# A change to a kernel

A Trainium2 kernel in raw Bass. Each change is traced through the code before it is run; then its result is given, and at the end why.

## The inputs

From the reference program:

~~~python
kernel_name = 'mk_macaron_d1_jaxref_r8_d86179'
_drawn_inputs = setup_inputs
def setup_inputs(seed: int=0):
    np.random.seed(seed)
    _w = jnp.asarray
    def _L0_attn_setup():
        import jax, jax.numpy as jnp
        import numpy as np
        import math
        D_MODEL, D_C, D_R, NH = (128, 128, 32, 16)
        HD = D_MODEL // NH
        B, T = (2, 256)
        def _rope_tables(T, d_R):
            inv_freq = 1.0 / 10000.0 ** (jnp.arange(0, d_R, 2, dtype=jnp.float32) / d_R)
            t = jnp.arange(T, dtype=jnp.float32)
            freqs = jnp.outer(t, inv_freq)
            return (jnp.cos(freqs), jnp.sin(freqs))
        def _rotary_apply(x, cos, sin):
            d = x.shape[-1]
            x1, x2 = (x[..., :d // 2], x[..., d // 2:])
            return jnp.concatenate([x1 * cos - x2 * sin, x2 * cos + x1 * sin], axis=-1)
        key = jax.random.key(seed)
        ks = jax.random.split(key, 8)
        s = lambda fan_in: 1.0 / math.sqrt(fan_in)
        return {'x': jax.random.normal(ks[0], (B, T, D_MODEL), jnp.float32), 'W_kv_down': jax.random.normal(ks[1], (D_MODEL, D_C), jnp.float32) * s(D_MODEL), 'W_k_up': jax.random.normal(ks[2], (D_C, D_MODEL), jnp.float32) * s(D_C), 'W_v_up': jax.random.normal(ks[3], (D_C, D_MODEL), jnp.float32) * s(D_C), 'W_q': jax.random.normal(ks[4], (D_MODEL, D_MODEL), jnp.float32) * s(D_MODEL), 'W_q_rope': jax.random.normal(ks[5], (D_MODEL, D_R), jnp.float32) * s(D_MODEL), 'W_k_rope': jax.random.normal(ks[6], (D_C, D_R), jnp.float32) * s(D_C), 'W_o': jax.random.normal(ks[7], (D_MODEL, D_MODEL), jnp.float32) * s(D_MODEL)}
    _L0_attn_in = _L0_attn_setup()
    def _L0_ffn_setup():
        import jax, jax.numpy as jnp
        import numpy as np
        TOP_K = 8
        NUM_EXPERTS = 32
        CAPACITY = 128
        key = jax.random.key(seed)
        k1, k2, k3, k4 = jax.random.split(key, 4)
        B, S, H, E, F = (2, 128, 128, NUM_EXPERTS, 96)
        return {'hidden_states': jax.random.normal(k1, (B, S, H), dtype=jnp.float32), 'gate_weight': jax.random.normal(k2, (E, H), dtype=jnp.float32) * 0.02, 'gate_up_proj': jax.random.normal(k3, (E, 2 * F, H), dtype=jnp.float32) * 0.02, 'down_proj': jax.random.normal(k4, (E, H, F), dtype=jnp.float32) * 0.02}
    _L0_ffn_in = _L0_ffn_setup()
    _d = {'L0_attn_x': _L0_attn_in['x'], 'L0_attn_W_kv_down': _L0_attn_in['W_kv_down'], 'L0_attn_W_k_up': _L0_attn_in['W_k_up'], 'L0_attn_W_v_up': _L0_attn_in['W_v_up'], 'L0_attn_W_q': _L0_attn_in['W_q'], 'L0_attn_W_q_rope': _L0_attn_in['W_q_rope'], 'L0_attn_W_k_rope': _L0_attn_in['W_k_rope'], 'L0_attn_W_o': _L0_attn_in['W_o'], 'L0_ffn_gate_weight': _L0_ffn_in['gate_weight'], 'L0_ffn_gate_up_proj': _L0_ffn_in['gate_up_proj'], 'L0_ffn_down_proj': _L0_ffn_in['down_proj']}
    _x0 = _d['L0_attn_x']
    _d['L0_attn_x'] = jax.random.normal(jax.random.fold_in(jax.random.key(seed), 1), (2, 1024, 128), dtype=_x0.dtype)
    del _x0
    return _d
def setup_inputs(seed=0):
    import zlib
    import numpy as np
    out = dict(_drawn_inputs(seed))
    spreads = {}
    factors = {'L0_ffn_gate_weight': 8.0, 'L0_ffn_gate_up_proj': 8.0, 'L0_ffn_down_proj': 8.0}
    for name, (base, spread) in spreads.items():
        noise = np.random.default_rng([zlib.crc32(name.encode()), seed]).standard_normal(out[name].shape)
        drawn = base * np.exp(spread * noise) if base else spread * noise
        out[name] = jnp.asarray(drawn.astype(out[name].dtype))
    for name, factor in factors.items():
        out[name] = (out[name] * factor).astype(out[name].dtype)
    return out
~~~

## The kernel

This version passes the check below. Parts that the changes do not touch are left out, as marked.

~~~python
from contextlib import ExitStack
import numpy as np
import concourse.bass as bass
from concourse import mybir
F32 = mybir.dt.float32
F32R = mybir.dt.float32r
BF16 = mybir.dt.bfloat16
ALU = mybir.AluOpType
ACT = mybir.ActivationFunctionType
AX = mybir.AxisListType
P = 128
B, T, D = 2, 1024, 128
N = B * T
NT = N // P
TB = T // P
NH, HD, DR = 16, 8, 32
E, F, TOPK, CAP = 32, 96, 8, 128
CE = 4
NCH = E // CE
BANK = 512
NPAIR = NH // 2
ROPE3 = 3 * DR
NOPE3 = 3 * HD
ROWS = ROPE3 + NOPE3
VW = 32
SCALE = 1.0 / float(np.sqrt(HD + DR))
EPS = 1e-5
UNROUTED = 4096.0
MASKED = -1e30
LOWEST = -3e38
TAKEN = -1e38
NG = 4
TG = NT // NG
LEAST = CAP * E // TOPK // P + 1
NEAR = (LEAST + 1) * P
RING = 2
WRING = 4
STILL = LEAST - 2
HALFQ = T // BANK
STEPS = [(0, 0), (0, 1), (1, 0), (0, 2), (1, 1), (0, 3), (1, 2), (1, 3), (1, 7), (1, 6), (1, 5), (1, 4)]
EARLY = max(n for n, (j, i) in enumerate(STEPS) if j == 0 or i < BANK // P)
OPENS = [min(n for n, (jj, _) in enumerate(STEPS) if jj == j) for j in range(T // BANK)]
CLOSES = [max(n for n, (jj, _) in enumerate(STEPS) if jj == j) for j in range(T // BANK)]
NS = len(STEPS)
DIAG = [n for n, (j, i) in enumerate(STEPS) if i * P >= j * BANK]
UNITS = []
# ... lines 47 to 51 left out
EARLYU = sum(1 for u in UNITS if u[0] < BANK // P)
NU = len(UNITS)
TURNED = EARLYU + 1
def column(b, t):
    return (t // BANK * B + b) * BANK + t % BANK
def piece(c):
    return slice(column(c // HALFQ, c % HALFQ * BANK), column(c // HALFQ, c % HALFQ * BANK) + BANK)
def place_of(m):
    return m if m < TURNED else m + 1
def unit_at(s):
    return s if s < TURNED else s - 1
SHARE = [4, 3, 4, 3, 4, 3, 4, 4, 3, 3, 3, 0]
LASTU = max(n for n in range(NS) if SHARE[n])
LATE = OPENS[1]
TH = BANK // P
BEFORE = [sum(SHARE[:n]) for n in range(NS + 1)]
NC = N // BANK
YORDER = (2, 3, 1, 0)
ORDER = ((0, 1, 2, 3), YORDER, (0, 1, 2, 3))
LBANK = ((2, 7), (6, 7))
PBANK = ((2, 3), (6, 5))
VALUES = [4 * NC + 2 + 4 * g for g in range(NG)]
NOPES = [(0, 0), (1, 0), (0, 2), (1, 2), (0, 1), (1, 1), (0, 3), (1, 3)]
ASM = [(side, c, h) for side in range(2) for h in range(2) for c in range(N // BANK)]
ASMBANK = ((2, 3, 4, 5), (0, 6, 7, 2), (3, 4, 5, 1), (0, 6, 7, 2))
NB = 6
BYDVE = [3] + [k for k in range(N // BANK, len(ASM)) if k % 4 >= 2]
def asm_outs(k):
    return k + 1 - sum(1 for v in BYDVE if v <= k), sum(1 for v in BYDVE if v <= k)
def build(nc, x_in, w_kv_down, w_k_up, w_v_up, w_q, w_q_rope, w_k_rope, w_o,
          gate_weight, gate_up_proj, down_proj, squares, cos3, sin3, iota, tokinfo, out):
    ctx = ExitStack()
    def sb(name, shape, dt=F32, stack=None):
        return (stack or ctx).enter_context(nc.sbuf_tensor(name, shape, dt))
    def sem(name):
        return ctx.enter_context(nc.semaphore(name))
    def flat(a):
        return a.rearrange("p a b -> p (a b)")
    def flat3(a):
        return a.rearrange("p a b c -> p (a b c)")
    def raw(a):
        return a.bitcast(F32)
    with ctx:
        guT_d = nc.dram_tensor("guT_d", [NCH, P, CE * 2 * F], F32).ap()
        dnT_d = nc.dram_tensor("dnT_d", [NCH, F, CE * D], F32).ap()
        kn_d = nc.dram_tensor("kn_d", [2, NH * HD, N], F32).ap()
        qn_d = nc.dram_tensor("qn_d", [2, NH * HD, N], F32).ap()
        x = sb("x", [P, NT, D])
        xn = sb("xn", [P, NT, D])
        xnT = sb("xnT", [D, N])
        sq = sb("sq", [P, 4, P])
        ident = sq[:, 0, :]
        identb = sb("identb", [P, P], BF16)
        beforeb = sb("beforeb", [P, P], BF16)
        maskQw = sb("maskQw", [P, 2 * P], BF16)
        maskQ = maskQw[:, P:2 * P]
        onesb = sb("onesb", [P, P], BF16)
        zerosb = sb("zerosb", [P, BANK], BF16)
        gate_n = sb("gate_n", [E, D])
        gateT = sb("gateT", [D, E])
        iota_s = sb("iota_s", [P, N])
        iotab = sb("iotab", [P, P], BF16)
        tokinfo_s = sb("tokinfo_s", [P, NT, 2])
        stats = sb("stats", [P, NT, 6])
        mv = sb("mv", [P, NT, 2])
        var = sb("var", [P, NT])
        sd = sb("sd", [P, NT])
        rstd = sb("rstd", [P, NT])
        wat = sb("wat", [P, 5, D])
        wrope = sb("wrope", [P, 2, DR])
        wswap = sb("wswap", [P, 2, DR])
        cs = sb("cs", [P, 2, BANK])
        spread = sb("spread", [P, 2, 2, ROPE3], F32R)
        choose = sb("choose", [P, 2, 2, 2, ROWS], F32R)
        onesf = sb("onesf", [P // 8, P])
        unit = sb("unit", [P, 1])
        spare = sb("spare", [P, 1])
        gus = [sb(f"gus{p}", [P, CE, 2, F]) for p in range(RING)]
        dns = [sb(f"dns{p}", [F, CE, D]) for p in range(RING)]
        moe = ExitStack()
        gus += [sb(f"gus{c}", [P, CE, 2, F], F32, moe) for c in range(RING, NCH)]
        dns += [sb(f"dns{c}", [F, CE, D], F32, moe) for c in range(RING, NCH)]
        xp = sb("xp", [P, NT, 3, D], BF16, moe)
        rem = [sb(f"rem{g}", [P, TG, D], F32, moe) for g in range(NG)]
        lg = sb("lg", [P, NT, E], F32, moe)
        ze = sb("ze", [P, NT, E + TOPK], F32, moe)
        pr = sb("pr", [P, NT, E], F32, moe)
        den = sb("den", [P, NT], F32, moe)
        rden = sb("rden", [P, NT], F32, moe)
# ... lines 141 to 170 left out
        V = sb("V", [P, NT, NH, HD], F32, att)
# ... lines 172 to 185 left out
        rb = sb("rb", [P, BANK], F32, pre)
        rh = [sb(f"rh{s}", [P, BANK], F32R, pre) for s in range(2)]
        rl = [sb(f"rl{s}", [P, BANK], F32R, pre) for s in range(2)]
        lh = [sb(f"lh{s}", [P, BANK], F32R, pre) for s in range(2)]
        ll = [sb(f"ll{s}", [P, BANK], F32R, pre) for s in range(2)]
        nw = [ra[0], ra[1], rb]
        pre.close()
        probs = [sb(f"probs{p}", [P, 4, BANK], F32, att) for p in range(RING)]
        oS = [sb(f"oS{j}", [P, BANK], F32, att) for j in range(2)]
        att.close()
        attn = xn
        ps = ctx.enter_context(nc.psum_tensor("ps", [P, 8, BANK], F32))
        x_in_s = [sem(f"x_in_s{g}") for g in range(NG)]
        gate_in, consts_in, iota_in, watt_in, cs_in = (sem(n) for n in ("gate_in", "consts_in", "iota_in", "watt_in", "cs_in"))
        bf_consts, memsets, rope_weights, unit_set = (sem(n) for n in ("bf_consts", "memsets", "rope_weights", "unit_set"))
        gate_turned, gate_copied = sem("gate_turned"), sem("gate_copied")
        nat_in = [sem(f"nat_in{p}") for p in range(WRING)]
        gu_turned, w_turned, w_copied = sem("gu_turned"), sem("w_turned"), sem("w_copied")
        w_stored = sem("w_stored")
        w_back = [sem(f"w_back{c}") for c in range(RING, NCH)]
        stat_done, moments, var_ready, sd_ready, rstd_ready, xn_ready = (
            sem(n) for n in ("stat_done", "moments", "var_ready", "sd_ready", "rstd_ready", "xn_ready"))
        turned, xnT_ready, logits_done = sem("turned"), sem("xnT_ready"), sem("logits_done")
        part0, rem1, part1, split_done = sem("part0"), sem("rem1"), sem("part1"), sem("split_done")
        lg_copied, soft, exp_done, weigh_step, pr_ready, info_step, info_ready, top8, replaced, routed, unrouted = (
            sem(n) for n in ("lg_copied", "soft", "exp_done", "weigh_step", "pr_ready", "info_step", "info_ready", "top8", "replaced",
                             "routed", "unrouted"))
        info_const, pos_done, posm_ready, act_step, nact_ready = (
            sem(n) for n in ("info_const", "pos_done", "posm_ready", "act_step", "nact_ready"))
        still_ready, hot_ready = sem("still_ready"), sem("hot_ready")
        placed_far = [sem(f"placed_far{k}") for k in range(2)]
        far_used = [sem(f"far_used{k}") for k in range(2)]
        gathered, indexed, bufT_ready, idx_ready, slot_step, slots_ready, gu_done, th_ready, silu_step, eo_done, eoh_ready, eol_ready = (
            sem(n) for n in ("gathered", "indexed", "bufT_ready", "idx_ready", "slot_step", "slots_ready", "gu_done", "th_ready",
                             "silu_step", "eo_done", "eoh_ready", "eol_ready"))
        placed, combined, y_closed, yT_ready, y_turned, added = (
            sem(n) for n in ("placed", "combined", "y_closed", "yT_ready", "y_turned", "added"))
        ckv_done, ckvT_ready, nope_done, nh_ready, nl_ready = (
            sem(n) for n in ("ckv_done", "ckvT_ready", "nope_done", "nh_ready", "nl_ready"))
        nw_ready = sem("nw_ready")
        nope_stored = [sem(f"nope_stored{u}") for u in range(2 * NC)]
        low_done, lowh_ready, lowl_ready, asm_done, asm_act, asm_dve = (
# ... lines 228 to 242 left out
        def ring_loop(e, step, first, last):
            with e.Fori(0, (last - first + 1) // RING) as i:
                for q in range(RING):
                    step(i * RING + (first + q), (first + q) % RING, i + (first + q) // RING)
# ... lines 247 to 251 left out
            def load_weights(c):
                if c >= WRING:
                    e.wait_ge(w_turned, c - WRING + 1)
                e.dma_start(wgn[c % WRING][:, :, :], gate_up_proj[c * CE:(c + 1) * CE].rearrange("e (s f) h -> f (e s) h", s=2)).then_inc(nat_in[c % WRING], 16)
                e.dma_start(wdn[c % WRING][:, :, :], down_proj[c * CE:(c + 1) * CE].rearrange("e h f -> h e f")).then_inc(nat_in[c % WRING], 16)
            def store_weights(c):
                e.wait_ge(w_copied, 2 * c + 4)
                e.dma_start(guT_d[c], flat3(gus[c][:, :, :, :])).then_inc(w_stored, 16)
                e.dma_start(dnT_d[c], flat(dns[c][:, :, :])).then_inc(w_stored, 16)
# ... lines 261 to 279 left out
            def store_nope(u):
                side, c = NOPES[u]
                dst, parts = ((qn_d, (nl[u % NB], nh[u % NB])), (kn_d, (nh[u % NB], nl[u % NB])))[side]
                e.wait_ge(nh_ready, u + 1)
                e.wait_ge(nl_ready, u + 1)
                for r, src in enumerate(parts):
                    e.dma_start(dst[r, :, piece(c)], raw(src[:, :])).then_inc(nope_stored[u], 16)
            def stage_shift(pair, p, j):
                e.wait_ge(shf_ready, 2 * pair + j + 2)
                for h in range(2):
                    e.dma_start(raw(Qst[p][h][ROWS:ROWS + 1, j * B * BANK:(j + 1) * B * BANK]), raw(shf[j][h * B * TH:(h + 1) * B * TH, :])).then_inc(shift_in[j][p], 16)
            def stage_pair(pair, p, part):
                for h in range(2):
                    rows = bass.ds((pair * 2 + h) * HD, HD)
                    cols = slice(part * B * BANK, (part + 1) * B * BANK)
                    mid = ROPE3 + HD
                    e.dma_start(raw(Kst[p][h][mid:ROWS, cols]), kn_d[:, rows, cols]).then_inc(stage_in[part][p], 16)
                    e.dma_start(raw(Qst[p][h][ROPE3:mid + HD, cols]), qn_d[:, rows, cols]).then_inc(stage_in[part][p], 16)
                    e.dma_start(raw(Kst[p][h][ROPE3:mid, cols]), kn_d[0, rows, cols]).then_inc(stage_in[part][p], 16)
                    e.dma_start(raw(Qst[p][h][mid + HD:ROWS, cols]), qn_d[1, rows, cols]).then_inc(stage_in[part][p], 16)
            def pair_step(pair, p, half):
                stage_shift(pair + 1, 1 - p, 0)
                e.wait_ge(scores_done, pair * 2 * NS + 2 * EARLY + 2)
                stage_pair(pair + RING, p, 0)
                stage_shift(pair + 1, 1 - p, 1)
                e.wait_ge(scores_done, (pair + 1) * 2 * NS)
                stage_pair(pair + RING, p, 1)
# ... lines 307 to 327 left out
        def _(e):
# ... lines 329 to 348 left out
            def split(k):
                for q in range(2):
                    e.tensor_copy(info[:, q, :, :], tokinfo_s[:, :, q:q + 1].broadcast_to([P, NT, E])).then_inc(info_const, 1)
                for g in range(NG):
                    u = k * NG + g
                    t = slice(g * TG, (g + 1) * TG)
                    e.wait_ge(part1, u + 1)
                    e.tensor_tensor(xp[:, t, 2, :], rem[g][:, :, :], xp[:, t, 1, :], ALU.subtract).then_inc(split_done, 1)
            e.wait_ge(iota_in, 16)
            e.tensor_copy(iotab[:, :], iota_s[:, 0:P]).then_inc(bf_consts, 1)
# ... lines 359 to 370 left out
            for side, part, block in ((0, 1, 0), (0, 0, 1), (0, 0, 2), (1, 0, 0), (1, 0, 1), (1, 1, 2)):
                e.tensor_copy(choose[:, side, part, :, ROPE3 + block * HD:ROPE3 + (block + 1) * HD], heads).then_inc(table_const, 1)
            e.wait_ge(xn_ready, 2 * NT)
            e.wait_ge(w_stored, 32 * (NCH - RING))
            e.memset(maskf[:, 0:BANK - P], 0.0).then_inc(mask_const, 1)
# ... lines 376 to 381 left out
            def stage_values(pair, p):
                e.wait_ge(pv_done, NS * (pair + 1))
                e.tensor_copy(Vst[p][:, :, :, 0:HD], V[:, :, bass.ds(pair * 2, 2), :]).then_inc(vst_ready, 1)
            def causal(pair, p):
                for n in DIAG:
                    j, kt = STEPS[n]
                    lo = kt * P - j * BANK
                    for b in range(B):
                        e.wait_ge(probs_ready, pair * 2 * NS + 2 * n + b + 1 + RING)
                        block = probs[n % RING][:, 2 * b:2 * b + 2, lo:lo + P]
                        e.affine_select(block, block, [[0, 2], [1, P]], ALU.is_ge, zero, base=0, channel_multiplier=-1).then_inc(masked, 1)
                    if n == DIAG[2] and pair + 1 < NPAIR:
                        stage_values(pair + 1, 1 - p)
# ... lines 395 to 415 left out
                causal(pair, pair % RING)
            e.wait_ge(vst_ready, NPAIR)
            e.wait_ge(wo_done, 1)
            split(1)
        @blk.scalar
        def _(e):
            e.dma_start(gate_n[:, :], gate_weight).then_inc(gate_in, 16)
            e.dma_start(sq[:, :, :], squares.rearrange("k p c -> p k c")).then_inc(consts_in, 16)
            e.dma_start(iota_s[:, 0:P], iota[:, 0:P].broadcast_to([P, P])).then_inc(iota_in, 16)
            e.dma_start(tokinfo_s[:, :, :], tokinfo).then_inc(consts_in, 16)
            e.sem_inc(xnT_ready, RING)
            e.wait_ge(unit_set, 1)
            def table_for(f):
                e.activation(spare[:, :], unit[:, :], f)
            table_for(ACT.Sqrt)
            def root(m, i):
                g = ORDER[m][i]
                t = slice(g * TG, (g + 1) * TG)
                e.wait_ge(var_ready, m * NG + i + 1)
                e.activation(sd[:, t], var[:, t], ACT.Sqrt).then_inc(sd_ready, 1)
            def turned_out(n, i):
                g = YORDER[i] if n == 1 else i
                e.wait_ge(turned, n * NG + i + 1)
                e.activation(xnT[:, g * BANK:(g + 1) * BANK], ps[:, i % RING, :], ACT.Copy).then_inc(xnT_ready, 1)
            def transposed(n, after=None):
                for g in range(NG):
                    turned_out(n, g)
                    if after and g >= 1:
                        after(g - 1)
                if after:
                    after(NG - 1)
            def first_part(k, g):
                t = slice(g * TG, (g + 1) * TG)
                e.wait_ge(xn_ready, 2 * k * NT + (g + 1) * TG)
                e.activation(xp[:, t, 0, :], xn[:, t, :], ACT.Copy).then_inc(part0, 1)
            def copy_logits(k, g):
                e.wait_ge(logits_done, k * NG + g + 1)
                e.activation(flat(lg[:, g * TG:(g + 1) * TG, :]), ps[:, LBANK[k][g % RING], g * TG * E:(g + 1) * TG * E], ACT.Copy).then_inc(lg_copied, 1)
            def second_part(k, g):
                t = slice(g * TG, (g + 1) * TG)
                e.wait_ge(rem1, k * NG + g + 1)
                e.activation(xp[:, t, 1, :], rem[g][:, :, :], ACT.Copy).then_inc(part1, 1)
            def exps(k):
                e.wait_ge(soft, 2 * (k + 1))
                e.activation(ze[:, :, :], ze[:, :, :], ACT.Exp).then_inc(exp_done, 1)
            def info_high(k):
                e.wait_ge(pr_ready, k + 1)
                e.activation(info[:, 2, :, :], pr[:, :, :], ACT.Copy).then_inc(info_step, 1)
            def info_mid(k):
                e.wait_ge(info_step, 3 * k + 2)
                e.activation(info[:, 3, :, :], wr[:, :, :], ACT.Copy).then_inc(info_step, 1)
            def experts(k):
                def gather_out(c, p):
                    e.wait_ge(gathered, k * NCH + c + 1)
                    e.wait_ge(gu_done, k * NCH + c + 1)
                    e.activation(flat(bufT[p][:, :, :]), ps[:, 0, :], ACT.Copy).then_inc(bufT_ready, 1)
                def step(c, p, h=0, first=False, last=False):
                    e.wait_ge(gu_done, k * NCH + c + 1 + RING)
                    e.wait_ge(silu_step, 2 * (k * NCH + c) + 1)
                    e.activation(flat(th[:, :, :]), ps[0:F, 1, :], ACT.Tanh, scale=0.5).then_inc(th_ready, 1)
                    if first and k == 0:
                        copy_weights(5)
# ... lines 478 to 483 left out
                    for q in range(CE):
                        ins = e.activation(eoh[p][:, q, :], ps[:, 1 + q // 2, q * D:(q + 1) * D], ACT.Copy, scale=wslot[p][:, q:q + 1])
                        if q % 2:
                            ins.then_inc(eoh_ready, 1)
# ... lines 488 to 505 left out
            def copy_weights(c):
                e.wait_ge(gu_turned, c + 1)
                e.activation(gus[c][:, :, :, :].rearrange("p (g e) s f -> p g (e s f)", g=2), ps[:, 4:6, 0:CE * F], ACT.Copy).then_inc(w_copied, 1)
                e.wait_ge(w_turned, c + 1)
                e.activation(flat(dns[c][:, :, :]), ps[0:F, 6, :], ACT.Copy).then_inc(w_copied, 1)
# ... lines 511 to 525 left out
            second_part(0, 0)
            first_part(0, 2)
            turned_out(0, 3)
            copy_logits(0, 2)
            first_part(0, 3)
            second_part(0, 1)
            copy_weights(1)
            copy_logits(0, 3)
            second_part(0, 2)
            copy_weights(2)
            second_part(0, 3)
            copy_weights(3)
            exps(0)
            experts(0)
            e.wait_ge(consts_in, 32)
            for c in range(NC):
                rows = slice(c * DR, (c + 1) * DR)
                e.activation(stacked[rows, :], sq[rows, 0, rows], ACT.Copy).then_inc(units_stacked, 1)
            for g in range(NG):
                root(1, g)
            e.wait_ge(w_stored, 32 * (NCH - RING))
            def compressed(i):
                c = YORDER[i]
                e.wait_ge(ckv_done, i + 1)
                e.activation(ckvT[:, c * BANK:(c + 1) * BANK], ps[:, 2 + i % RING, :], ACT.Copy).then_inc(ckvT_ready, 1)
            transposed(1, after=compressed)
            def low_high(side):
                e.wait_ge(low_done, side + 1)
                e.activation(lh[side][:, :], ps[:, side, :], ACT.Copy).then_inc(lowh_ready, 1)
            def rope_high(side):
                e.wait_ge(rsum_ready, side + 1)
                e.activation(rh[side][:, :], ra[side][:, :], ACT.Copy).then_inc(hi_ready, 1)
            def assembled(k):
                side, c, h = ASM[k]
                e.wait_ge(asm_done, k + 1)
                e.activation((Qst, Kst)[side][0][h][0:ROWS, piece(c)], ps[0:ROWS, ASMBANK[k // NC][c], :], ACT.Copy).then_inc(asm_act, 1)
            def nope_whole(u):
                e.wait_ge(nope_done, u + 1)
                if u >= len(nw):
                    e.wait_ge(nl_ready, u - len(nw) + 1)
                e.activation(nw[u % len(nw)][:, :], ps[:, u % NC, :], ACT.Copy).then_inc(nw_ready, 1)
# ... lines 567 to 579 left out
            def copy_values(pair, j):
                e.wait_ge(pv_done, (pair + 2) * NS + CLOSES[j] + 1)
                e.wait_ge(o_turned, pair * 2 + j + 1)
                e.activation(oS[j][:, :], ps[:, 4 + j, :], ACT.Copy).then_inc(oS_ready, 1)
            def pair_step(pair, p, half, first=False):
                if first:
                    e.wait_ge(nl_ready, 2 * NC)
                for n, (j, kt) in enumerate(STEPS):
                    lo = max(0, kt * P - j * BANK)
                    for b in range(B):
                        e.wait_ge(scores_done, pair * 2 * NS + 2 * n + b + 1)
                        if b == 0:
                            e.wait_ge(pv_done, (pair + 2) * NS + n + 1 - RING)
                        e.activation(probs[n % RING][:, 2 * b:2 * b + 2, lo:BANK], ps[:, 2 * b:2 * b + 2, lo:BANK],
                                     ACT.Exp, scale=SCALE).then_inc(probs_ready, 1)
                    if n == 0 and not first:
                        copy_values(pair - 1, 1)
                    if n == CLOSES[0] + 2:
                        copy_values(pair, 0)
            pair_step(0, 0, 0, first=True)
            ring_loop(e, pair_step, 1, NPAIR - 2)
            pair_step(NPAIR - 1, 1, 0)
            copy_values(NPAIR - 1, 1)
            table_for(ACT.Sqrt)
            transposed(2)
            root(2, 0)
            root(2, 1)
            turned_out(3, 0)
            root(2, 2)
            first_part(1, 0)
            root(2, 3)
            turned_out(3, 1)
            copy_logits(1, 0)
            table_for(ACT.Exp)
            first_part(1, 1)
            turned_out(3, 2)
            copy_logits(1, 1)
            second_part(1, 0)
            first_part(1, 2)
            turned_out(3, 3)
            copy_logits(1, 2)
            first_part(1, 3)
            second_part(1, 1)
            copy_logits(1, 3)
            second_part(1, 2)
            second_part(1, 3)
            exps(1)
            experts(1)
        @blk.vector
        def _(e):
            e.sem_inc(added, RING)
            def tiles(g):
                return range(g * TG, (g + 1) * TG)
            def group(g):
                return slice(g * TG, (g + 1) * TG)
            def add(n, i):
                if n == 1:
                    e.wait_ge(wo_done, i + 1)
                    g, bank = i, 2 + i % RING
                else:
                    e.wait_ge(y_turned, (n // 2) * NG + i + 1)
                    g, bank = YORDER[i], i % RING
                e.tensor_tensor(x[:, group(g), :], x[:, group(g), :], ps[:, bank, :].rearrange("p (t d) -> p t d", d=D), ALU.add).then_inc(added, 1)
            def stat(m, i):
                if m == 0:
                    e.wait_ge(x_in_s[i], 16)
                else:
                    e.wait_ge(added, NG * (m - 1) + i + 1 + RING)
                for t in tiles(ORDER[m][i]):
                    e.bn_stats(stats[:, t, :], x[:, t, :]).then_inc(stat_done, 1)
            def moment(m, i):
                e.wait_ge(stat_done, NT * m + TG * (i + 1))
                for t in tiles(ORDER[m][i]):
                    e.bn_aggr(mv[:, t, :], stats[:, t, :]).then_inc(moments, 1)
            def variance(m, i):
                t = group(ORDER[m][i])
                e.wait_ge(moments, NT * m + TG * (i + 1))
                e.tensor_scalar(var[:, t], mv[:, t, 1], EPS, None, ALU.add).then_inc(var_ready, 1)
            def norm(m, i):
                g = ORDER[m][i]
                e.wait_ge(sd_ready, m * NG + i + 1)
                e.reciprocal(rstd[:, group(g)], sd[:, group(g)]).then_inc(rstd_ready, 1)
                e.wait_ge(rstd_ready, m * NG + i + 1)
                if m >= 1:
                    e.wait_ge(split_done, NG)
                for t in tiles(g):
                    e.tensor_scalar(xn[:, t, :], x[:, t, :], mv[:, t, 0:1], rstd[:, t:t + 1],
                                    ALU.subtract, ALU.mult).then_inc(xn_ready, 1)
            def rest_of(k, g):
                e.wait_ge(part0, k * NG + g + 1)
                e.tensor_tensor(rem[g][:, :, :], xn[:, group(g), :], xp[:, group(g), 0, :], ALU.subtract).then_inc(rem1, 1)
            def wide_of(a, n=E):
                return a.unsqueeze(2).broadcast_to([P, NT, n])
            def best(k, g):
                e.wait_ge(lg_copied, k * NG + g + 1)
                for t in tiles(g):
                    e.max(t8[:, t, :], lg[:, t, :]).then_inc(top8, 1)
                e.wait_ge(top8, k * NT + (g + 1) * TG)
                for t in tiles(g):
                    e.match_replace(rep[:, t, :], t8[:, t, :], lg[:, t, :], LOWEST).then_inc(replaced, 1)
            def choice(k, g):
                e.wait_ge(replaced, k * NT + (g + 1) * TG)
                e.tensor_scalar(maskb[:, group(g), :], rep[:, group(g), :], TAKEN, None, ALU.is_lt).then_inc(routed, 1)
                e.tensor_scalar(rep[:, group(g), :], rep[:, group(g), :], TAKEN, UNROUTED, ALU.is_ge, ALU.mult).then_inc(unrouted, 1)
            def pos_of(k, first, last):
                return ps[:, PBANK[k][first > 0], first * TG * E:last * TG * E].rearrange("p (t e) -> p t e", e=E)
            def masked_positions(k, first, last):
                e.wait_ge(unrouted, k * NG + last)
                e.wait_ge(pos_done, 2 * k + 1 + (first > 0))
                t = slice(first * TG, last * TG)
                e.tensor_tensor(posm[:, t, :], pos_of(k, first, last), rep[:, t, :], ALU.add).then_inc(posm_ready, 1)
            def active(k):
                a0 = 3 * k
                e.tensor_reduce(least[:, TG:NT], pos_of(k, 1, NG)[0:1], AX.X, ALU.min).then_inc(act_step, 1)
                e.wait_ge(act_step, a0 + 1)
                e.tensor_scalar(least[:, TG:NT], least[:, TG:NT], float(CAP), None, ALU.is_lt).then_inc(act_step, 1)
                e.wait_ge(act_step, a0 + 2)
                e.tensor_reduce(nactf[:, :], least[:, TG:NT], AX.X, ALU.add).then_inc(act_step, 1)
                e.wait_ge(act_step, a0 + 3)
                e.tensor_scalar(nact[:, :], nactf[:, :], float(TG), float(LEAST), ALU.add, ALU.max).then_inc(nact_ready, 1)
            def below_best(k):
                e.wait_ge(top8, (k + 1) * NT)
                e.tensor_tensor(ze[:, :, 0:E], lg[:, :, :], t8[:, :, 0:1].broadcast_to([P, NT, E]), ALU.subtract).then_inc(soft, 1)
                e.tensor_tensor(ze[:, :, E:E + TOPK], t8[:, :, :], t8[:, :, 0:1].broadcast_to([P, NT, TOPK]), ALU.subtract).then_inc(soft, 1)
            def weights(k):
                e.wait_ge(exp_done, k + 1)
                e.tensor_reduce(den[:, :], ze[:, :, E:E + TOPK], AX.X, ALU.add).then_inc(weigh_step, 1)
                e.wait_ge(weigh_step, 2 * k + 1)
                e.reciprocal(rden[:, :], den[:, :]).then_inc(weigh_step, 1)
                e.wait_ge(weigh_step, 2 * k + 2)
                e.scalar_tensor_tensor(out=pr[:, :, :], in0=ze[:, :, 0:E], scalar=0.25, in1=wide_of(rden[:, :]), op0=ALU.mult, op1=ALU.mult).then_inc(pr_ready, 1)
            def weight_rest(k):
                e.wait_ge(info_step, 3 * k + 1)
                e.tensor_tensor(wr[:, :, :], pr[:, :, :], info[:, 2, :, :], ALU.subtract).then_inc(info_step, 1)
            def weight_last(k):
                e.wait_ge(info_step, 3 * k + 3)
                e.wait_ge(info_const, 2 * (k + 1))
                e.tensor_tensor(info[:, 4, :, :], wr[:, :, :], info[:, 3, :, :], ALU.subtract).then_inc(info_ready, 1)
            def hot(c, p, t):
                for q in range(CE):
                    ins = e.tensor_scalar(onehot[p][:, bass.ds(t, 1), q, :].rearrange("p o c -> p (o c)"), iotab[:, :],
                                          posm[:, bass.ds(t, 1), c * CE + q:c * CE + q + 1].rearrange("p a b -> p (a b)"),
                                          None, ALU.is_equal)
                return ins
            def still_hots(c, p, first=0, last=STILL):
                for t in range(first, last):
                    hot(c, p, t).then_inc(still_ready, 1)
            def more_hots(c, p, n):
                with e.Fori(STILL, n - 1) as t:
                    hot(c, p, t)
                hot(c, p, n - 1).then_inc(hot_ready, 1)
            def route(k):
                rest_of(k, 0)
                best(k, 0)
                norm(2 * k, 3)
                choice(k, 0)
                best(k, 1)
                rest_of(k, 1)
                choice(k, 1)
                best(k, 2)
                rest_of(k, 2)
                choice(k, 2)
                best(k, 3)
                choice(k, 3)
                rest_of(k, 3)
                masked_positions(k, 0, 1)
                below_best(k)
                masked_positions(k, 1, NG)
                active(k)
                if k == 0:
                    e.wait_ge(bf_consts, 2)
                e.wait_ge(posm_ready, 2 * k + 2)
                still_hots(0, 0)
            def experts(k):
                e.wait_ge(nact_ready, k + 1)
                n = e.value_load(nact[0:1, 0:1], min_val=LEAST, max_val=NT)
                def slots(c, p):
                    u = k * NCH + c
                    e.wait_ge(indexed, u + 1)
                    e.wait_ge(placed, (u + 1) * CE)
                    e.tensor_copy(idx[:, :, 0:5], ps[:, 3, 0:CE * 8].rearrange("p (e w) -> p e w", w=8)[:, :, 0:5]).then_inc(idx_ready, 1)
                    e.wait_ge(idx_ready, u + 2)
                    e.scalar_tensor_tensor(out=tok[p][:, :], in0=idx[:, :, 1], scalar=float(P), in1=idx[:, :, 0],
                                           op0=ALU.mult, op1=ALU.add).then_inc(slot_step, 1)
                    e.tensor_tensor(wtmp[:, :], idx[:, :, 2], idx[:, :, 3], ALU.add).then_inc(slot_step, 1)
                    e.wait_ge(slot_step, 2 * u + 2)
                    e.tensor_tensor(wslot[p][:, :], wtmp[:, :], idx[:, :, 4], ALU.add).then_inc(slots_ready, 1)
                def place_far(c, p):
                    with e.If(n > NEAR // P):
                        for q in range(CE):
                            if c * CE + q >= 1:
                                e.wait_ge(far_used[k], c * CE + q)
                            e.tensor_scalar(far[:, :], iota_s[:, NEAR:N], tok[p][:, q:q + 1], None, ALU.is_equal).then_inc(placed_far[k], 1)
                def place_near(c, p):
                    u = k * NCH + c
                    for q in range(CE):
                        e.wait_ge(combined, (u + 1) * CE + q + 1)
                        e.tensor_scalar(place[q][:, :], iota_s[:, 0:NEAR], tok[p][:, q:q + 1], None, ALU.is_equal).then_inc(placed, 1)
                def step(c, p):
# ... lines 779 to 784 left out
                    e.scalar_tensor_tensor(out=flat(ga[:, :, :]), in0=flat(th[:, :, :]), scalar=1.0, in1=ps[0:F, 1, :],
                                           op0=ALU.add, op1=ALU.mult).then_inc(silu_step, 1)
                    e.wait_ge(silu_step, 2 * u + 2)
                    e.tensor_tensor(flat(hT[:, :, :]), flat(ga[:, :, :]), ps[0:F, 2, :], ALU.mult).then_inc(silu_step, 1)
                    if last:
                        place_near(c, p)
# ... lines 791 to 797 left out
                    for q in range(CE):
                        if q % 2 == 0:
                            e.wait_ge(eoh_ready, 2 * u + q // 2 + 1)
                        ins = e.scalar_tensor_tensor(out=eol[p][:, q, :], in0=ps[:, 1 + q // 2, q * D:(q + 1) * D], scalar=wslot[p][:, q:q + 1],
                                                     in1=eoh[p][:, q, :], op0=ALU.mult, op1=ALU.subtract)
                        if q % 2:
                            ins.then_inc(eol_ready, 1)
# ... lines 805 to 823 left out
            def front(m):
# ... lines 825 to 830 left out
                variance(m, 1)
                norm(m, 0)
                stat(m, 3)
                moment(m, 2)
                variance(m, 2)
                norm(m, 1)
                moment(m, 3)
                variance(m, 3)
                norm(m, 2)
            front(0)
            route(0)
            experts(0)
            for i in range(NG):
# ... lines 844 to 848 left out
                if i >= 2:
                    norm(1, i - 2)
            moment(1, NG - 1)
            variance(1, NG - 1)
            norm(1, NG - 2)
            norm(1, NG - 1)
            def rotate(side):
                e.wait_ge(rope_done, side + 1)
                e.tensor_tensor(ra[side][:, :], ps[:, 4 + 2 * side, :], cs[:, 0, :], ALU.mult).then_inc(ra_ready, 1)
                if side:
                    e.wait_ge(rsum_ready, side)
                e.tensor_tensor(rb[:, :], ps[:, 5 + 2 * side, :], cs[:, 1, :], ALU.mult).then_inc(rb_ready, 1)
                e.wait_ge(ra_ready, side + 1)
                e.wait_ge(rb_ready, side + 1)
                e.tensor_tensor(ra[side][:, :], ra[side][:, :], rb[:, :], ALU.add).then_inc(rsum_ready, 1)
            def rope_low(side):
                e.wait_ge(hi_ready, side + 1)
                e.tensor_tensor(rl[side][:, :], ra[side][:, :], rh[side][:, :], ALU.subtract).then_inc(lo_ready, 1)
            def low_rest(side):
                e.wait_ge(lowh_ready, side + 1)
                e.tensor_tensor(ll[side][:, :], ps[:, side, :], lh[side][:, :], ALU.subtract).then_inc(lowl_ready, 1)
# ... lines 870 to 896 left out
            def shift(pair, j):
                if pair >= 1:
                    e.wait_ge(shift_in[j][(pair - 1) % RING], 32 * ((pair - 1) // RING + 1))
                e.wait_ge(mx_turned, 2 * pair + j + 2)
                e.tensor_scalar(shf[j][:, :], ps[0:4 * TH, 7 - j, 0:P], -1.0, None, ALU.mult).then_inc(shf_ready, 1)
            def join(pair):
                e.wait_ge(mx_ready, (pair + 1) * NU + RING)
                e.tensor_tensor(mx[:, :, :], mxh[1][:, :, :], mxh[2][:, :, :], ALU.max).then_inc(mx_joined, 1)
            def normalise(pair, j):
                u = pair * 2 + j
                e.wait_ge(o_turned, u + 3)
                o = ps[:, 4 + j, :].rearrange("p (t s c) -> p t s c", t=4, s=4)
                e.wait_ge(attn_ready, u + 2)
                e.reciprocal(ord_[:, :, :], o[:, :, :, HD]).then_inc(oden_ready, 1)
                e.wait_ge(oden_ready, u + 1)
                for b in range(B):
                    dst = attn[:, b * TB + 4 * j:b * TB + 4 * j + 4, pair * 2 * HD:(pair + 1) * 2 * HD].rearrange("p t (h c) -> p t h c", h=2)
                    ins = e.tensor_tensor(dst, o[:, :, 2 * b:2 * b + 2, 0:HD],
                                          ord_[:, :, 2 * b:2 * b + 2].unsqueeze(3).broadcast_to([P, 4, 2, HD]), ALU.mult)
                ins.then_inc(attn_ready, 1)
            def attend(pair, first=False, last=False):
# ... lines 918 to 945 left out
        def _(e):
# ... lines 947 to 954 left out
            def idle_work(bank, times):
                for _ in range(times):
                    e.matmul(ps[:, bank, :], zerosb[:, 0:P], zerosb[:, :], start=True, stop=True, skip_group_check=True)
            def turn(n, i, src, idle=0):
                g = YORDER[i] if n == 1 else i
                e.wait_ge(xnT_ready, n * NG + i + 1)
                idle_work(i % RING, idle)
                if n != 2:
                    e.wait_ge(xn_ready, (n - n // 3) * NT + (i + 1) * TG)
                for q in range(TG):
                    ins = e.transpose(ps[:, i % RING, q * P:(q + 1) * P], src[:, g * TG + q, :], ident)
                ins.then_inc(turned, 1)
            def transposes(n, src, after=None):
                for g in range(NG):
                    turn(n, g, src)
                    if after and g >= 1:
                        after(g - 1)
                if after:
                    after(NG - 1)
            def logits(k, g, idle=1):
                if g >= RING:
                    e.wait_ge(lg_copied, k * NG + g - RING + 1)
                idle_work(LBANK[k][g % RING], idle)
                e.wait_ge(xnT_ready, 3 * k * NG + g + 1 + RING)
                for t in range(g * TG, (g + 1) * TG):
                    ins = e.matmul(ps[:, LBANK[k][g % RING], t * E:(t + 1) * E], xnT[:, t * P:(t + 1) * P], gateT[:, :], start=True, stop=True)
                ins.then_inc(logits_done, 1)
            def turn_weights(c, idle=1):
                e.wait_ge(w_copied, 2 * c + 1)
                idle_work(4, idle)
                e.wait_ge(nat_in[c % WRING], 32 * (c // WRING + 1))
                for q in range(2 * CE):
                    ins = e.transpose(ps[:, 4 + q // CE, (q % CE) * F:(q % CE + 1) * F], wgn[c % WRING][:, q, :], ident[0:F, 0:F])
                ins.then_inc(gu_turned, 1)
                e.wait_ge(w_copied, 2 * c + 2)
                for q in range(CE):
                    ins = e.transpose(ps[0:F, 6, q * D:(q + 1) * D], wdn[c % WRING][:, q, :], ident)
                ins.then_inc(w_turned, 1)
# ... lines 993 to 1012 left out
            def experts(k):
                def open_sums():
                    for j in range(NC):
                        e.matmul(ps[:, 4 + j, :], zerosb[:, 0:P], zerosb[:, :], start=True, stop=False, skip_group_check=True)
                def index(c, p, t, first=False, last=False):
                    for q in range(CE):
                        ins = e.matmul(ps[:, 3, q * 8:q * 8 + 5], onehot[p][:, bass.ds(t, 1), q, :].rearrange("p o c -> p (o c)"),
                                       info[:, :, bass.ds(t, 1), c * CE + q].rearrange("p w a -> p (w a)"),
                                       start=first and q == 0, stop=last, skip_group_check=True)
                    if last:
                        ins.then_inc(indexed, 1)
                def gather_tile(c, p, t, with_index, first=False, last=False):
                    for part in range(3):
                        ins = e.matmul(ps[:, 0, :], xp[:, bass.ds(t, 1), part, :].rearrange("p o d -> p (o d)"),
                                       onehot[p][:, bass.ds(t, 1), :, :].rearrange("p o e c -> p (o e c)"),
                                       start=first and part == 0, stop=last and part == 2, skip_group_check=True)
                    if last:
                        ins.then_inc(gathered, 1)
                    if with_index:
                        index(c, p, t, first, last)
                def gather_still(c, p, with_index=True):
                    u = k * NCH + c
                    e.wait_ge(bufT_ready, u + 1)
                    e.wait_ge(idx_ready, u + 1)
                    e.wait_ge(split_done, k * NG + 1)
                    for t in range(STILL):
                        e.wait_ge(still_ready, u * STILL + t + 1)
                        gather_tile(c, p, t, with_index, first=t == 0)
                def gather_more(c, p, with_index=True):
                    e.wait_ge(split_done, (k + 1) * NG)
                    e.wait_ge(hot_ready, k * NCH + c + 1)
                    with e.Fori(STILL, n - 1) as t:
                        gather_tile(c, p, t, with_index)
                    gather_tile(c, p, n - 1, with_index, last=True)
                def find(c, p):
                    e.wait_ge(info_ready, k + 1)
                    e.wait_ge(idx_ready, k * NCH + c + 1)
                    for t in range(STILL):
                        index(c, p, t, first=t == 0)
                    with e.Fori(STILL, n - 1) as t:
                        index(c, p, t)
                    index(c, p, n - 1, last=True)
                def turn_sums(i):
                    e.wait_ge(yT_ready, k * NC + i + 1)
                    e.wait_ge(added, 2 * k * NG + i + 1)
                    for q in range(TG):
                        t = YORDER[i] * TG + q
                        ins = e.transpose(ps[:, i % RING, q * D:(q + 1) * D], yT[:, t * P:(t + 1) * P], ident)
                    ins.then_inc(y_turned, 1)
# ... lines 1062 to 1079 left out
                def combine(c, p):
# ... lines 1081 to 1091 left out
                    if c == NCH - 1:
                        close(p)
                        return
                    e.wait_ge(eol_ready, 2 * (u + 2))
                    for q in range(CE):
# ... lines 1097 to 1151 left out
            e.transpose(ps[:, 2, 0:E], gate_n[:, :], ident[0:E, 0:E]).then_inc(gate_turned, 1)
            turn(0, 0, xn, 4)
            turn(0, 1, xn, 3)
            e.wait_ge(gate_copied, 1)
            logits(0, 0)
            turn_weights(0)
            turn(0, 2, xn, 1)
            logits(0, 1)
            turn(0, 3, xn, 2)
            logits(0, 2)
            turn_weights(1)
# ... lines 1163 to 1175 left out
            def compress(i):
                c = YORDER[i]
                e.wait_ge(xnT_ready, NG + i + 1 + RING)
                if i >= RING:
                    e.wait_ge(ckvT_ready, i - 1)
                e.matmul(ps[:, 2 + i % RING, :], wat[:, 0, :], xnT[:, c * BANK:(c + 1) * BANK], start=True, stop=True).then_inc(ckv_done, 1)
            transposes(1, xn, compress)
            def rope(side):
                src = (xnT, ckvT)[side]
                for v, w in enumerate((wrope, wswap)):
                    for c in range(NC):
                        ins = e.matmul(ps[c * DR:(c + 1) * DR, 4 + 2 * side + v, :], w[:, 1 - side, :], src[:, c * BANK:(c + 1) * BANK],
                                       start=True, stop=True, skip_group_check=True)
                ins.then_inc(rope_done, 1)
            def low(side):
                src = (xnT, ckvT)[side]
                for c in range(NC):
                    ins = e.matmul(ps[c * DR:(c + 1) * DR, side, :], wat[:, (3, 1)[side], 0:DR], src[:, c * BANK:(c + 1) * BANK],
                                   start=True, stop=True, skip_group_check=True)
                ins.then_inc(low_done, 1)
# ... lines 1196 to 1220 left out
            def nope(u):
                side, c = NOPES[u]
                src, w = ((xnT, 3), (ckvT, 1))[side]
                if u >= NC:
                    e.wait_ge(nw_ready, u - NC + 1)
                e.matmul(ps[:, u % NC, :], wat[:, w, :], src[:, c * BANK:(c + 1) * BANK], start=True, stop=True, skip_group_check=True).then_inc(nope_done, 1)
            def values(g):
                e.wait_ge(nw_ready, NC + g + 1)
                for q in range(TG):
                    t = TG * g + q
                    ins = e.matmul(ps[:, g, q * P:(q + 1) * P], ckvT[:, t * P:(t + 1) * P], wat[:, 2, :], start=True, stop=True)
                ins.then_inc(v_done, 1)
            def beside(m):
                if m % 2 == 0 and m // 2 < 2 * NC:
                    nope(m // 2)
                if m in VALUES:
                    values(VALUES.index(m))
# ... lines 1238 to 1279 left out
            def turn_maxima(pair, j):
                if j == 0:
                    e.wait_ge(mx_ready, pair * NU + EARLYU + RING)
                else:
                    e.wait_ge(mx_joined, pair + 1)
                e.transpose(ps[0:4 * TH, 7 - j, 0:P], (mxh[0], mx)[j][:, :, :].rearrange("p q t -> p (q t)"), ident).then_inc(mx_turned, 1)
# ... lines 1286 to 1290 left out
            def turn_out(pair, j):
                u = pair * 2 + j
                e.wait_ge(oS_ready, u + 1 + 2)
                for q in range(4):
                    ins = e.transpose(ps[:, 4 + j, q * P:(q + 1) * P], oS[j][:, q * P:(q + 1) * P], ident)
                ins.then_inc(o_turned, 1)
# ... lines 1297 to 1311 left out
                def unit(n, k, of):
                    if not last:
                        maxima(pair + 1, 1 - p, half + p, BEFORE[n] + SHARE[n] * k // of, BEFORE[n] + SHARE[n] * (k + 1) // of)
# ... lines 1315 to 1356 left out
            for g in range(NG):
# ... lines 1358 to 1362 left out
                ins.then_inc(wo_done, 1)
            turn(3, 0, xn, 20)
            turn(3, 1, xn, 4)
            logits(1, 0, 2)
            turn(3, 2, xn, 4)
            logits(1, 1, 2)
            turn(3, 3, xn, 4)
            logits(1, 2, 2)
            logits(1, 3, 2)
# ... lines 1372 to 1380 left out
_INS = ['L0_attn_x', 'L0_attn_W_kv_down', 'L0_attn_W_k_up', 'L0_attn_W_v_up', 'L0_attn_W_q', 'L0_attn_W_q_rope',
        'L0_attn_W_k_rope', 'L0_attn_W_o', 'L0_ffn_gate_weight', 'L0_ffn_gate_up_proj', 'L0_ffn_down_proj']
def constants():
    a = np.arange(P)
    before = (a[:, None] < a[None, :]).astype(np.float32)
# ... lines 1386 to 1390 left out
    return {
        "squares": squares.astype(np.float32),
        "cos3": np.tile(np.concatenate([c, c]), (3, 1)).astype(np.float32),
        "sin3": np.tile(np.concatenate([-s, s]), (3, 1)).astype(np.float32),
# ... lines 1395 to 1397 left out
def kernel(**inputs):
# ... lines 1399 to 1403 left out
    for name, a in {**given, **constants()}.items():
        arrays[f"in_{name}"] = a
        args.append(nc.dram_tensor(f"in_{name}", a.shape, mybir.dt.from_np(a.dtype), kind="ExternalInput").ap())
    args.append(nc.dram_tensor("out_0", (B, T, D), F32, kind="ExternalOutput").ap())
    build(nc, *args)
    r = run_bass_kernel_spmd(nc, [arrays], core_ids=[0])
    return r.results[0]["out_0"]
~~~

## The check

Each version is built for the chip and then run in the instruction-level simulator with its race detector on. The run must end, and the outputs must be finite and agree with the reference within bounds. A version can fail by a data race, a semaphore race, a deadlock, NaN or inf, wrong values, a read of memory that it has not written, or a refusal by the build. The simulator fills memory that was never written with NaN and refuses most reads of bytes that still belong to an earlier tile.

## Change 1, to the kernel above

~~~diff
--- before.py
+++ after.py
@@ -117,6 +117,7 @@
         var = sb("var", [P, NT])
         sd = sb("sd", [P, NT])
         rstd = sb("rstd", [P, NT])
+        moved = sb("moved", [P, NT])
         wat = sb("wat", [P, 5, D])
         wrope = sb("wrope", [P, 2, DR])
         wswap = sb("wswap", [P, 2, DR])
@@ -203,8 +204,8 @@
         gu_turned, w_turned, w_copied = sem("gu_turned"), sem("w_turned"), sem("w_copied")
         w_stored = sem("w_stored")
         w_back = [sem(f"w_back{c}") for c in range(RING, NCH)]
-        stat_done, moments, var_ready, sd_ready, rstd_ready, xn_ready = (
-            sem(n) for n in ("stat_done", "moments", "var_ready", "sd_ready", "rstd_ready", "xn_ready"))
+        stat_done, moments, var_ready, sd_ready, rstd_ready, moved_ready, xn_ready = (
+            sem(n) for n in ("stat_done", "moments", "var_ready", "sd_ready", "rstd_ready", "moved_ready", "xn_ready"))
         turned, xnT_ready, logits_done = sem("turned"), sem("xnT_ready"), sem("logits_done")
         part0, rem1, part1, split_done = sem("part0"), sem("rem1"), sem("part1"), sem("split_done")
         lg_copied, soft, exp_done, weigh_step, pr_ready, info_step, info_ready, top8, replaced, routed, unrouted = (
@@ -433,6 +434,12 @@
                 t = slice(g * TG, (g + 1) * TG)
                 e.wait_ge(var_ready, m * NG + i + 1)
                 e.activation(sd[:, t], var[:, t], ACT.Sqrt).then_inc(sd_ready, 1)
+            def normed(m, i):
+                g = ORDER[m][i]
+                e.wait_ge(moved_ready, (m - 1) * NG + i + 1)
+                e.wait_ge(split_done, NG)
+                for t in range(g * TG, (g + 1) * TG):
+                    e.activation(xn[:, t, :], x[:, t, :], ACT.Identity, scale=rstd[:, t:t + 1], bias=moved[:, t:t + 1]).then_inc(xn_ready, 1)
             def turned_out(n, i):
                 g = YORDER[i] if n == 1 else i
                 e.wait_ge(turned, n * NG + i + 1)
@@ -543,6 +550,7 @@
                 e.activation(stacked[rows, :], sq[rows, 0, rows], ACT.Copy).then_inc(units_stacked, 1)
             for g in range(NG):
                 root(1, g)
+                normed(1, g)
             e.wait_ge(w_stored, 32 * (NCH - RING))
             def compressed(i):
                 c = YORDER[i]
@@ -603,11 +611,15 @@
             table_for(ACT.Sqrt)
             transposed(2)
             root(2, 0)
+            normed(2, 0)
             root(2, 1)
+            normed(2, 1)
             turned_out(3, 0)
             root(2, 2)
+            normed(2, 2)
             first_part(1, 0)
             root(2, 3)
+            normed(2, 3)
             turned_out(3, 1)
             copy_logits(1, 0)
             table_for(ACT.Exp)
@@ -661,7 +673,9 @@
                 e.reciprocal(rstd[:, group(g)], sd[:, group(g)]).then_inc(rstd_ready, 1)
                 e.wait_ge(rstd_ready, m * NG + i + 1)
                 if m >= 1:
-                    e.wait_ge(split_done, NG)
+                    e.scalar_tensor_tensor(out=moved[:, group(g)], in0=mv[:, group(g), 0], scalar=-1.0, in1=rstd[:, group(g)],
+                                           op0=ALU.mult, op1=ALU.mult).then_inc(moved_ready, 1)
+                    return
                 for t in tiles(g):
                     e.tensor_scalar(xn[:, t, :], x[:, t, :], mv[:, t, 0:1], rstd[:, t:t + 1],
                                     ALU.subtract, ALU.mult).then_inc(xn_ready, 1)
~~~

### Trace

**Step 1. The hunks.**
- h1 allocates `moved`, `[P, NT]` F32, which is 64 bytes a partition.
- h2 adds the semaphore `moved_ready`.
- h3 adds ScalarE `normed(m, i)`. It waits on `moved_ready` and `split_done`, reads `x`, `rstd` and `moved`, writes four tiles of `xn`, and increments `xn_ready` four times.
- h4 calls `normed(1, g)` after each `root(1, g)`.
- h5 puts `normed(2, 0..3)` directly after `root(2, 0..3)`, among `turned_out(3, ..)`, `first_part(1, 0)` and `copy_logits(1, 0)`.
- h6 changes VectorE `norm`. For m >= 1 it writes `moved`, increments `moved_ready` and returns. The `split_done` wait and the `xn` writes leave VectorE for those passes.

**Step 2. Arithmetic and operands.** The old result was `(x - mean) * rstd`. The new one is `rstd*x + moved`, with `moved = (mean * -1.0) * rstd`. These agree apart from rounding. The Trainium skill's page on ScalarE gives `func(scale * in + bias)`, with scale and bias allowed as `[128,1]` per-partition operands, and `rstd[:, t:t + 1]` and `moved[:, t:t + 1]` have that shape. `mv[:, group(g), 0]`, `rstd[:, group(g)]` and `moved[:, group(g)]` are all `[P, 4]`, all in SBUF, and all start at partition 0. The same page lists identity among the cheap functions in every table set. Nothing here is illegal or of the wrong value.

**Step 3. Who writes `moved` and `rstd` before ScalarE reads them?** For m=1, i=0, `norm` waits for `sd_ready` at 5, writes `rstd`, waits for `rstd_ready` at 5, then writes `moved` and brings `moved_ready` to 1. `normed(1, 0)` waits for (1-1)*4+0+1 = 1. Middle: `norm(1, 2)` makes it 3, matching the wait for 3. Last: 4 matches 4. `e.wait_ge(moved_ready, (m - 1) * NG + i + 1)` covers both operands, since `moved` was computed after the `rstd` wait. The mean in `mv` was completed before `variance`, which waits on `moments`. `x` was covered by `added` before `stat`, and that chain leads to `moved_ready` too.

**Step 4. Can the new ScalarE writes of `xn` in pass 1 hit readers of pass 0?** The readers are the TensorE transposes of n=0, `first_part(0, g)` and `rest_of(0, g)`. `turned_out(0, g)` waits for the transposes on ScalarE. `first_part` is on ScalarE with `part0`, and `rest_of` waits for it. `rem1` leads to `part1` and then to `split_done`. `e.wait_ge(split_done, NG)` has moved into `normed` along with the writes, so the removed wait has its replacement.

**Step 5. Does pass 1 stall?** ScalarE runs `root(1,0)`, `normed(1,0)`, `root(1,1)` and so on. `normed(1,0)` needs `norm(1, 0)`, which VectorE issues at i=2 of its loop and which needs only `root(1,0)`, already done. `add(0, 2)` needs `y_turned`, and TensorE's `turn_sums` waits on `yT_ready` and `added`. The producer of `yT_ready` is in ScalarE's `experts`, partly left out, and `experts(0)` precedes all these roots. `norm(1, 1)` comes at i=3 with `root(1,1)` before `normed(1,1)`. The last two, `norm(1, NG - 2)` and `norm(1, NG - 1)`, follow `variance(1, NG - 1)` and need `sd_ready` at 7 and 8. `root(1,2)` precedes `normed(1,2)`, and `root(1,3)` follows it, once `moved_ready` is 3. No cycle arises in pass 1.

**Step 6. Counts of `xn_ready`.** Pass 0 gives 16 from VectorE. Pass 1 gives 16 from ScalarE, in `ORDER[1]`. TensorE's `turn(1, i)` waits for 16+4(i+1), and GpSimd waits for `2 * NT` = 32. Pass 2 reaches 48, and `turn(3, 0)` waits for (3-1)*16+4 = 36. Each count keeps its meaning. All pass 0 `norm` work precedes `moved_ready` 1 on the way through the expert chain, so the change of incrementing engine does not mix the counts.

**Step 7. Pass 2 and the old contents of `xn`.** `attn = xn` is read by the n=2 transposes. `transposed(2)` on ScalarE waits for all four `turned` counts before `root(2, 0)`. The new `xn` writes come after that, so no reader of `attn` remains.

**Step 8. Does pass 2 stall?** The ScalarE order printed after the change is: `root(2, 0)`, `normed(2, 0)`, `root(2, 1)`, `normed(2, 1)`, `turned_out(3, 0)`, `root(2, 2)`, `normed(2, 2)`, `first_part(1, 0)`, `root(2, 3)`, `normed(2, 3)`, `turned_out(3, 1)`, `copy_logits(1, 0)`.

`front(m)` on VectorE issues `norm(m, 0)`, `norm(m, 1)` and `norm(m, 2)`, and its last line is `norm(m, 2)`. So `moved_ready` is 4+3 = 7 after it. `normed(2, 0)`, `(2, 1)` and `(2, 2)` wait for 5, 6 and 7, and these are met: `root(2, i)` always precedes `normed(2, i)`, and `turned_out(3, 0)` needs only the first tiles.

`norm(2, 3)` is in `route(1)`, whose first three lines are `rest_of(k, 0)`, `best(k, 0)`, `norm(2 * k, 3)`. `rest_of(1, 0)` waits for `part0` at 5, from `first_part(1, 0)`, which is before `normed(2, 3)` and so met.

`best(1, 0)` begins with `e.wait_ge(lg_copied, k * NG + g + 1)`, which is 5. Pass 0 supplies four through `copy_logits(0, 0..3)`. The fifth comes from `copy_logits(1, 0)` on ScalarE, which sits after `normed(2, 3)`.

`normed(2, 3)` waits for `moved_ready` at (2-1)*4+3+1 = 8. The eighth increment is `norm(2, 3)` alone, behind `best(1, 0)` on VectorE.

**Step 9. Is the cycle real?** ScalarE stands at `moved_ready >= 8` and cannot reach `copy_logits(1, 0)`. VectorE stands at `lg_copied >= 5` and cannot reach `norm(2, 3)`. Both queues run in order, so neither passes its wait. Before the change `root(2, 3)` did not wait on `norm(2, 3)`, only on `var_ready`, which `front` supplies; ScalarE then went on to the logits copy. The calls of `front(2)` and `route(1)` are in omitted lines, but `route`'s body, `front`'s `norm` calls and the required counts are printed, and `moved_ready` has no other increment.

**Step 10. The remaining places.** The later `add` that overwrites `x` needs `wo_done`, which depends on `xn_ready` from pass 1. Pass 2 rewrites `rstd` and `moved` after that too. No race appears there.

**Step 11. Weighing.** Values, operands, orderings and pass 1 all close. The two-engine cycle of steps 8 and 9 is met on every schedule, near the start of the second routing. The forecast is a hang there, with ScalarE in `normed(2, 3)` and VectorE in `best(1, 0)`.

Verdict before the run: it deadlocks (chance of passing: 3 in 100).

### Result

The version deadlocked.

~~~text
DeadlockException: Deadlock detected!
simulate(): machine quiescent with 56 timeline(s) still parked — deadlock:
  core 0 I-1557: parked on SemWait { wait: SyncWait { sync_type: semaphore, id: 134, ant_name: Some("moved_ready"), wait_mode: sem_ge_imm, wait_value: Some(8), wait_reg: None }, receive_overhead_ns: 4 }
  core 0 I-364: parked on SemWait { wait: SyncWait { sync_type: semaphore, id: 182, ant_name: Some("added"), wait_mode: sem_ge_imm, wait_value: Some(11), wait_reg: None }, receive_overhead_ns: 0 }
  core 0 I-4087: parked on SemWait { wait: SyncWait { sync_type: semaphore, id: 143, ant_name: Some("lg_copied"), wait_mode: sem_ge_imm, wait_value: Some(5), wait_reg: None }, receive_overhead_ns: 7 }
[cut]
~~~

## Trying a fix

Steps 8 and 9 found this cycle: I-1557, `moved_ready` at 8, is `normed(2, 3)`; I-4087, `lg_copied` at 5, is `best(1, 0)`. I-364, `added` at 11, likely only follows; the message is cut. A repair must issue `copy_logits(1, 0)` before `normed(2, 3)`.

~~~diff
--- before.py
+++ after.py
@@ -620,7 +620,7 @@
             first_part(1, 0)
             root(2, 3)
-            normed(2, 3)
             turned_out(3, 1)
             copy_logits(1, 0)
+            normed(2, 3)
             table_for(ACT.Exp)
             first_part(1, 1)
~~~

`turned_out(3, 1)` and `copy_logits(1, 0)` need `xn_ready` only to 40, which `normed(2, 1)` gives. The fifth `lg_copied` then frees `best(1, 0)` and `norm(2, 3)`, whose `sd_ready` of 12 is already there. `turn(3, 3)` and `first_part(1, 3)` need 48, and both still get it without a cycle. Counts and space are unchanged. The remaining risk is rounding near a top-8 choice, or an unseen line, and it is small. Chance of passing: 90 in 100.

The patched version passed the check.

The run confirms that the cycle is gone and that the check finds no second fault behind it; the patched version was not run on a chip. The cause's "A repair must issue `copy_logits(1, 0)` before `normed(2, 3)`" is too strong: calling `norm(2, 3)` before `best(1, 0)` would also break the cycle. The patch gives up only normalising the last group before that copy, an order which the starting kernel did not have either. The reading of `added` rested on left-out lines.

## Why change 1 failed

The rule: a wait on an in-order engine must not stand before work which the producer of the awaited increment itself needs. The placing of `normed(2, 3)` among ScalarE's calls broke it, given the order of `best` and `norm` in `route`.

Before the change, ScalarE had no wait on `norm(2, 3)` ahead of the logits copy.

A chip would likely hang as well (not run): the cycle is in the code's semaphore waits.

The trace in hindsight. The forecast was right, and steps 8 and 9 decided it. Step 5's placing of the producer of `yT_ready` in ScalarE's `experts` and step 10's link from `wo_done` to `xn_ready` rested on left-out lines. The calls of `front(2)` and `route(1)` were also unprinted; the waits reported settle that the kernel reached them, so pass 1 did not stall. The patched version settles that the remaining new operands and orders satisfy the simulator's check.

To carry over. When a change adds a wait to an in-order engine, as by moving work to it from another, find the call that makes each awaited increment and list what the producing engine waits for first. If any of those waits is met only behind the new wait, the two engines deadlock, even when all earlier groups go through.
